# A change to a kernel

A Trainium2 kernel in raw Bass. Each change is traced through the code before it is run; then its result is given, and at the end why.

## The inputs

From the reference program:

~~~python
kernel_name = 'mk_decoder_postln_d2_seqx_r4_48f079'
~~~

The reference program's inputs, by name, type and shape:

~~~text
x: float32 [8, 256, 512]
ctx_1024: float32 [8, 256, 256]
fside_BxSx2_0: float32 [8, 256, 2]
mask_BxS2_bf1: bool [8, 256]
L0_attn_Wqkv: float32 [512, 16, 96]
L0_attn_bqkv: float32 [16, 96]
L0_attn_Wout: float32 [16, 32, 512]
L0_attn_bout: float32 [512]
L0_xattn_Wq: float32 [512, 2048]
L0_xattn_Wk: float32 [256, 1024]
L0_xattn_Wv: float32 [256, 1024]
L0_xattn_Wo: float32 [2048, 512]
L0_ffn_w1: float32 [1365, 512]
L0_ffn_w3: float32 [1365, 512]
L0_ffn_w2: float32 [512, 1365]
L1_attn_Wqa: float32 [512, 384]
L1_attn_Wqb: float32 [384, 2048]
L1_attn_Wkva: float32 [512, 192]
L1_attn_Wkvb: float32 [128, 3072]
L1_attn_Wo: float32 [2048, 512]
L1_xattn_Wq: float32 [512, 512]
L1_xattn_Wkv: float32 [256, 1024]
L1_xattn_Wout: float32 [512, 512]
L1_xattn_bout: float32 [512]
L1_ffn_w1: float32 [2048, 512]
L1_ffn_b1: float32 [2048]
L1_ffn_w2: float32 [512, 2048]
L1_ffn_b2: float32 [512]
~~~

## The kernel

This version passes the check below. Parts that the changes do not touch are left out, as marked.

~~~python
from contextlib import ExitStack
import numpy as np
import concourse.bass as bass
from concourse import mybir
ALU = mybir.AluOpType
ACT = mybir.ActivationFunctionType
AX_X = mybir.AxisListType.X
F32 = mybir.dt.float32
F32R = mybir.dt.float32r
BF16 = mybir.dt.bfloat16
I32 = mybir.dt.int32
P = 128
B, S, D = 8, 256, 512
QT = S // P
DK = D // P
# ... lines 16 to 22 left out
    def round(self, i, before=0):
# ... lines 24 to 48 left out
FIRST_STEPS = 5
NEWTON_STEPS = 10
LN_STEPS = 3 + NEWTON_STEPS + 1
def row_statistics(core, step, e, r, w, n=QT):
# ... lines 53 to 76 left out
def normalise_rows(core, step, e, r, out, w, n=QT):
# ... lines 78 to 80 left out
class Turns:
# ... lines 82 to 92 left out
    def bank(self, b, use):
        return self.numbers[b if isinstance(b, int) else 1, use] % 2
def has(b, whose):
    return not isinstance(b, int) or {"prev": b > 0, "here": b < B, "next": b < B - 1}[whose]
# ... lines 97 to 109 left out
class Room:
# ... lines 111 to 114 left out
    def ps(self, name, shape, dt=F32):
        return self.ctx.enter_context(self.nc.psum_tensor(f"{self.name}_{name}_ps", shape, dt))
# ... lines 117 to 122 left out
def opening_stage(core, wv, wo, bv, bo, x_in, xwq, xwk, xwv, xwo, ctx_T, mask_rows, kept, landing, load_ahead):
    nc = core.nc
    SH, SD = 16, 32
    H, KV, HD, CK = 16, 8, 128, 2
    QUARTERS, PER = 4, 4
# ... lines 128 to 130 left out
    PR = 3
    PARTS = 10
    FIRST, LAST = -9, HEADS + 12
    with ExitStack() as ctx:
# ... lines 135 to 143 left out
        kT = m.sb("kT", [P, 2, 2, 2, S], F32R)
# ... lines 145 to 147 left out
        nmax = m.sb("nmax", [P, PR, QT])
        p = m.sb("p", [P, PR, QT, S])
        den = m.sb("den", [P, PR, QT])
        pT = m.sb("pT", [P, 2, 2, QT, S], F32R)
# ... lines 152 to 162 left out
        a_ps = m.ps("a", [P, 2, 512])
        q_ps = m.ps("q", [P, 512])
        s_ps = m.ps("s", [P, 2, 512])
# ... lines 166 to 177 left out
        a_full, a_hi, a_out = m.sem("a_full"), m.sem("a_hi"), m.sem("a_out")
        q_full, q_hi, q_out = m.sem("q_full"), m.sem("q_hi"), m.sem("q_out")
        s_full, s_out, exped = m.sem("s_full"), m.sem("s_out"), m.sem("exped")
# ... lines 181 to 204 left out
        for g in range(QUARTERS):
            for c in range(PARTS):
                first = (-4, -4, -3, -3, -2, -2, 1, 2, 3, 4)[c] if g == 0 else PER * B * g + (-3 if c < 2 else -2 if c < 6 else 5)
                parts[first].append((g, c))
        def part(of, c):
# ... lines 210 to 218 left out
        def _(sp):
# ... lines 220 to 244 left out
            sp.wait_ge(a_full, a_at["sum", 0, 0] + 1)
# ... lines 246 to 267 left out
        def _(pool):
# ... lines 269 to 274 left out
            def add_bias(b):
                if b == 0:
                    pool.wait_ge(s0_full, 3 * 16)
                pool.wait_ge(a_full, a_at["x0", b, QT - 1] + 1)
                xb = core.x[:, b * QT:(b + 1) * QT, :]
                pool.tensor_tensor(xb, xb, bo_sb[:, :].unsqueeze(1).broadcast_to([P, QT, D]), ALU.add).then_inc(bo_in, 1)
            def split_context(u):
                pool.wait_ge(c_full, (u + 1) * 16)
                if u >= 2:
                    pool.wait_ge(a_full, a_at["v", u - 2, 0] + 1)
# ... lines 285 to 304 left out
        def _(pe):
            def a_bank(use):
                n = a_at[use]
                if n >= 2:
                    before = order[n - 2]
                    if before in out_at:
                        pe.wait_ge(a_out, out_at[before] + 1)
# ... lines 312 to 314 left out
            def summed_rows(use):
# ... lines 316 to 320 left out
                mm.then_inc(a_full, 1)
            def x_over(use, b, q):
# ... lines 323 to 329 left out
                mm.then_inc(a_full, 1)
            def first_values(use, b):
# ... lines 332 to 337 left out
                mm.then_inc(a_full, 1)
            def first_output(use, b, q):
                pe.wait_ge(a_hi, hi_at["v0", b, 0] + 1)
                pe.matmul(a_bank(use), vT[:, q * P:(q + 1) * P], wo_sum[:, :], start=True, stop=True).then_inc(a_full, 1)
            def keys(use, u):
# ... lines 343 to 352 left out
                mm.then_inc(a_full, 1)
            def values(use, u):
# ... lines 355 to 364 left out
                mm.then_inc(a_full, 1)
            def probabilities_over(use, h):
# ... lines 367 to 371 left out
                mm.then_inc(a_full, 1)
# ... lines 373 to 387 left out
            def scores(h):
                u = h // PER
                if h % PER == 0:
                    pe.wait_ge(a_out, out_at["k", u, 0] + 1)
                if h % 2 == 0:
                    pe.wait_ge(q_out, h // 2 + 1)
                if h >= 2:
                    pe.wait_ge(s_out, (h - 1) * QT)
                for q in range(QT):
                    for n, (of, by) in enumerate(PASSES):
                        mm = pe.matmul(s_ps[:, h % 2, q * S:(q + 1) * S], qT[:, of, h % 4, q * P:(q + 1) * P],
                                       kT[:, u % 2, by, h % PER // 2, :], start=(n == 0), stop=(n == 2))
                mm.then_inc(s_full, 1)
            def outputs(h):
                u, j = h // PER, h % PER // 2
                pe.wait_ge(a_out, out_at["p", h, 0] + 1)
                if h % PER == 0:
                    pe.wait_ge(a_out, out_at["v", u, 0] + 1)
# ... lines 406 to 456 left out
        def _(act):
            def high(use):
                kind, n, q = use
                at = a_at[use]
                act.wait_ge(a_full, at + 1)
                t = a_ps[:, at % 2, :]
                if kind == "p":
                    act.copy(pT[:, n % 2, 0, :, :], t.rearrange("p (k n) -> p k n", k=QT)).then_inc(a_hi, 1)
                elif kind == "k":
                    if n >= 2:
                        act.wait_ge(s_full, (n - 1) * PER)
                    act.copy(kT[:, n % 2, 0, :, :], t.rearrange("p (j n) -> p j n", j=2)).then_inc(a_hi, 1)
# ... lines 469 to 472 left out
                elif kind == "v0":
                    if n == 0:
                        act.wait_ge(summed, 3)
                    else:
                        act.wait_ge(a_full, a_at["y0", n - 1, QT - 1] + 1)
                    act.activation(vT[:, :], t[:, 0:S], ACT.Identity, bias=bv_sum[:, :]).then_inc(a_hi, 1)
                elif kind == "x0":
                    if n and q == 0:
                        act.wait_ge(a_full, a_at["v0", n - 1, 0] + 1)
# ... lines 482 to 495 left out
            for i in steps:
# ... lines 497 to 499 left out
                if 1 <= i <= HEADS:
                    h = i - 1
                    for q in range(QT):
                        act.wait_ge(s_out, h * QT + q + 1)
# ... lines 504 to 509 left out
                if i % 2 and 4 <= i < HEADS + 4:
                    pair = (i - 4) // 2
                    act.wait_ge(o_full, pair + 1)
# ... lines 513 to 516 left out
                for g, c in parts[i]:
                    if c == 0:
                        act.wait_ge(raw_kv, (g + 1) * 32)
                        if g:
                            act.wait_ge(a_full, a_at["v", g * B - 1, 0] + 1)
# ... lines 522 to 529 left out
                    act.copy(part(wh, c), part(landing, c)).then_inc(w_hi, 1)
        @block.vector
        def _(dve):
            norm = Steps(dve, norm_steps, LN_STEPS)
            first = Steps(dve, norm_steps, FIRST_STEPS)
            def low(use):
# ... lines 536 to 540 left out
                else:
                    dve.wait_ge(a_full, at + 1)
                if kind == "p":
                    of, to = t.rearrange("p (k n) -> p k n", k=QT), pT[:, n % 2, :, :, :]
                elif kind == "k":
                    of, to = t.rearrange("p (j n) -> p j n", j=2), kT[:, n % 2, :, :, :]
                elif kind == "v":
                    of, to = t.rearrange("p (k n) -> p k n", k=QT), v[:, n % 2, :, :, :]
                if kind in ("p", "k", "v"):
                    dve.tensor_tensor(to[:, 1], of, to[:, 0].bitcast(F32), ALU.subtract).then_inc(a_out, 1)
                elif kind == "y0":
# ... lines 552 to 554 left out
                    dve.tensor_tensor(xq, t, xq, ALU.add).then_inc(a_out, 1)
                else:
                    dve.tensor_copy(wo_sum[:, :], t).then_inc(a_out, 1)
# ... lines 558 to 586 left out
            for i in steps:
                if 1 <= i <= HEADS:
                    h = i - 1
                    dve.wait_ge(s_full, h + 1)
                    if h >= 2:
                        dve.wait_ge(exped, (h - 1) * QT)
                    for q in range(QT):
                        dve.tensor_tensor_reduce(ms[:, h % 2, q, :], s_ps[:, h % 2, q * S:(q + 1) * S], bias[:, h // PER % B, :],
                                                 -SCALE, 3.0e38, ALU.add, ALU.min, nmax[:, h % PR, q:q + 1]).then_inc(s_out, 1)
# ... lines 596 to 612 left out
                if i % 2 and 4 <= i < HEADS + 4:
                    pair = (i - 4) // 2
                    two = slice(2 * pair % 4, 2 * pair % 4 + 2)
                    dve.wait_ge(o_hi, pair + 1)
# ... lines 617 to 630 left out
                for b in range(B):
                    if i == PER * b - 7:
                        dve.wait_ge(a_out, out_at["y0", b, QT - 1] + 1)
# ... lines 634 to 654 left out
                for g, c in parts[i]:
                    dve.wait_ge(w_hi, g * PARTS + c + 1)
                    dve.tensor_tensor(part(wl, c), part(landing, c), part(wh, c).bitcast(F32), ALU.subtract).then_inc(w_lo, 1)
def ternary_ffn_stage(core, w1, w3, w2, count, raw, w1_full, ahead, ahead_behind):
    nc = core.nc
    FT = w1.shape[2] // P
    N = FT * DK
    RING = 3
    with ExitStack() as ctx:
# ... lines 664 to 667 left out
        MC = 4 * P
        junk = m.sb("junk", [P, MC], BF16)
        part = m.sb("part", [P, 3, N * P // MC])
# ... lines 671 to 682 left out
        a_ps = m.ps("a", [P, 2, 512])
# ... lines 684 to 690 left out
        a_full, a_hi, a_out = m.sem("a_full"), m.sem("a_hi"), m.sem("a_out")
# ... lines 692 to 697 left out
        def _(sp):
            for n, (to, of, _) in list(enumerate(flat))[1:]:
                if n == 2:
                    sp.wait_ge(tern, 1)
                sp.dma_start(to[:, :].rearrange("p (k n) -> p k n", k=of.shape[1]), of).then_inc(raw_full[n], 16)
# ... lines 703 to 714 left out
        def _(pe):
# ... lines 716 to 719 left out
            def x_over(b):
                pe.wait_ge(xs_full, b + 1)
                for q in range(QT):
                    pe.wait_ge(a_out, b * QT + q + 1)
                    for k in range(DK):
                        mm = pe.transpose(a_ps[:, q, k * P:(k + 1) * P], xs[:, q, k * P:(k + 1) * P], core.ident[:, :])
                    mm.then_inc(a_full, 1)
            def round_of(b, more):
                pe.wait_ge(a_out, b * QT + QT + QT)
# ... lines 729 to 758 left out
        def _(act):
# ... lines 760 to 767 left out
            def x_high(b):
                for q in range(QT):
                    act.wait_ge(a_full, b * QT + q + 1)
                    act.copy(xh[:, :, q * P:(q + 1) * P],
                             a_ps[:, q, :].rearrange("p (k n) -> p k n", k=DK)).then_inc(a_hi, 1)
# ... lines 773 to 785 left out
        def _(dve):
            dve.sem_inc(a_out, QT)
            dve.sem_inc(h_out, 1)
            dve.sem_inc(y_out, QT)
            for n, (of, _, to) in enumerate(flat):
                dve.wait_ge(raw_full[n], 16)
                dve.wait_ge(absed, (n + 1) * (N * P // MC))
                dve.tensor_reduce(mag[:, n:n + 1], part[:, n, :], AX_X, ALU.add).then_inc(mag_ready, 1)
# ... lines 794 to 806 left out
            def x_low(b):
                for q in range(QT):
                    dve.wait_ge(a_hi, b * QT + q + 1)
                    dve.tensor_tensor(xl[:, :, q * P:(q + 1) * P], a_ps[:, q, :].rearrange("p (k n) -> p k n", k=DK),
                                      xh[:, :, q * P:(q + 1) * P].bitcast(F32), ALU.subtract).then_inc(a_out, 1)
# ... lines 812 to 843 left out
def latent_attention_stage(core, weights, rope_cos, rope_sin):
    nc = core.nc
    H, HD, NOPE, PE_D, LORA = 16, 128, 64, 64, 128
    QL = weights["wqa"].tile.shape[2] // P
    PAIRS = H // 2
    HC = 4
    SCALE = 1.0 / float(np.sqrt(HD))
    PR = 4
# ... lines 852 to 856 left out
    with ExitStack() as ctx:
# ... lines 858 to 869 left out
        kT = m.sb("kT", [P, 4, S])
        c = m.sb("c", [P, QT, LORA])
        nmax = m.sb("nmax", [P, PR, QT])
# ... lines 873 to 879 left out
        def in_place(n, spec, **sizes):
            first = taken[0]
# ... lines 882 to 885 left out
        pT = in_place(2 * QT * S, "t q s", t=2, q=QT)
# ... lines 887 to 890 left out
        a_ps = m.ps("a", [P, 2, 512])
        s_ps = m.ps("s", [P, 2, 512])
# ... lines 893 to 897 left out
        a_full, a_out = m.sem("a_full"), m.sem("a_out")
        s_full, s_out = m.sem("s_full"), m.sem("s_out")
# ... lines 900 to 946 left out
        def _(pe):
            def a_bank(at):
                pe.wait_ge(a_out, at[0] + 1)
                return a_ps[:, at[1], :]
            def s_bank(at):
                pe.wait_ge(s_out, at[0] + 1)
                return s_ps[:, at[1], :]
            def x_over(b, at, q):
# ... lines 955 to 958 left out
                mm.then_inc(a_full, 1)
            def latents(at, x_at, j):
                if j == 0:
                    pe.wait_ge(a_out, x_at + 3)
# ... lines 963 to 968 left out
                mm.then_inc(a_full, 1)
            def latent_rows(at, q):
# ... lines 971 to 974 left out
                mm.then_inc(s_full, 1)
            def query_rows(at, l_at, chunk, q):
                if l_at is not None:
                    pe.wait_ge(a_out, l_at + 3)
# ... lines 979 to 982 left out
                mm.then_inc(s_full, 1)
            def pair_queries(b, at, j):
                if j % 2 == 0:
                    use = ("here", "rows", j // 2, QT - 1)
                    last = s_turns.at(b, use) if j else rows0_at(b)
                    pe.wait_ge(s_out, last + 3)
# ... lines 989 to 993 left out
                mm.then_inc(a_full, 1)
            def pair_keys(b, j):
                pe.wait_ge(k_out, b * PAIRS + j + 1)
                pe.matmul(k_ps[:, :], wkb_sb[:, 0, 2 * j * NOPE:2 * (j + 1) * NOPE], lT[:, QL, :],
                          start=True, stop=True).then_inc(k_full, 1)
            def pair_over(b, j):
                pair_queries(b, a_turn(b, ("here", "qT", j)), j)
                pair_keys(b, j)
            def rotated_over(b, at, q):
                if q == 0:
                    pe.wait_ge(s_out, c_at(b) + 3)
                pe.transpose(a_bank(at)[:, 0:P], pe2[:, q, :, :], core.ident[:, :]).then_inc(a_full, 1)
            def scores(b, h):
                if h % 2 == 0:
                    pe.wait_ge(a_out, a_turns.at(b, ("here", "qT", h // 2)) + 3)
                    pe.wait_ge(k_out, b * PAIRS + 1 + h // 2 + 1)
                t = s_bank(s_turn(b, ("here", "s", h, 0)))
                for q in range(QT):
                    mm = pe.matmul(t[:, q * S:q * S + (q + 1) * P], qT[:, h % 4, q * P:(q + 1) * P],
                                   kT[:, h % 4, 0:(q + 1) * P], start=True, stop=True)
                mm.then_inc(s_full, 1)
            def probabilities_over(b, h):
                pe.wait_ge(p_full, b * H + h + 1)
                t = a_bank(a_turn(b, ("here", "pT", h))).rearrange("p (k n) -> p k n", k=QT)
# ... lines 1018 to 1021 left out
                mm.then_inc(a_full, 1)
            def outputs(b, h):
                pe.wait_ge(a_out, a_turns.at(b, ("here", "pT", h)) + 3)
                if h % 2 == 0:
                    pe.wait_ge(o_out, b * PAIRS + h // 2 + 1)
                at = (h % 2) * S
                pe.matmul(o_ps[:, at:at + S], c[:, 0, :], pT[:, h % 2, 0, :], start=True, stop=False)
                mm = pe.matmul(o_ps[:, at + P:at + S], c[:, 1, :], pT[:, h % 2, 1, P:S], start=False, stop=True)
                if h % 2:
                    mm.then_inc(o_full, 1)
            def project(b, h):
                if h % 2 == 0:
                    pe.wait_ge(o_out, b * PAIRS + 1 + h // 2 + 1)
# ... lines 1035 to 1042 left out
            def round_of(b):
                for q in range(QT):
                    rotated_over(b, a_turn(b, ("here", "pe", q)), q)
                pair_over(b, 0)
                for i in range(STEPS):
                    if 1 <= i <= H:
                        scores(b, i - 1)
                    for use in s_turns.steps[i]:
                        if use[1] == "rows" and use[0] == "here":
# ... lines 1052 to 1056 left out
                    if i % 2 and (i + 1) // 2 < PAIRS:
                        pair_over(b, (i + 1) // 2)
                    if has(b, "next"):
# ... lines 1060 to 1064 left out
                        for use in s_turns.steps[i]:
                            if use[0:2] == ("next", "rows"):
# ... lines 1067 to 1074 left out
            for h in range(H):
                pe.matmul(a_bank((h, h % 2)), wvbT_sb[:, 0, h * P:(h + 1) * P], wo_sb[:, h, :],
                          start=True, stop=True).then_inc(a_full, 1)
# ... lines 1078 to 1091 left out
        def _(act):
            def bank(at):
                act.wait_ge(a_full, at[0] + 1)
                return a_ps[:, at[1], :]
            def take(at, of, n):
                t = bank(at)
                if of == "x":
                    act.copy(xT[:, :, n * P:(n + 1) * P], t.rearrange("p (k n) -> p k n", k=DK)).then_inc(a_out, 1)
                    if n == QT - 1:
                        act.sem_inc(xs_free, 1)
                elif of == "l":
                    act.copy(lT[:, n:n + 2, :], t.rearrange("p (j n) -> p j n", j=2)).then_inc(a_out, 1)
                elif of == "pe":
                    for h in range(4):
                        rows = slice(PE_D, P) if h % 2 == 0 else slice(0, PE_D)
                        cp = act.copy(kT[rows, h, n * P:(n + 1) * P], t[rows, 0:P])
                    cp.then_inc(a_out, 1)
                elif of == "qT":
                    h = 2 * n % 4
                    act.copy(qT[:, h:h + 2, :], t.rearrange("p (h n) -> p h n", h=2)).then_inc(a_out, 1)
                elif of == "pT":
                    act.copy(pT[:, n % 2, 0, :], t[:, 0:S])
                    act.copy(pT[:, n % 2, 1, P:S], t[:, S + P:2 * S]).then_inc(a_out, 1)
            def exponentials(b, h):
                act.wait_ge(s_out, s_turns.at(b, ("here", "s", h, 0)) + 3)
                for q in range(QT):
                    act.activation(p[:, h % PR, q, 0:(q + 1) * P], ms[:, h % 2, q, 0:(q + 1) * P], ACT.Exp,
                                   scale=-1.0, bias=nmax[:, h % PR, q:q + 1],
                                   accum_out=den[:, h % PR, q:q + 1]).then_inc(exped, 1)
            def pair_keys(b, j):
                act.wait_ge(k_full, b * PAIRS + j + 1)
                h = 2 * j % 4
                act.copy(kT[0:NOPE, h, :], k_ps[0:NOPE, :])
                act.copy(kT[NOPE:P, h + 1, :], k_ps[NOPE:P, :]).then_inc(k_out, 1)
            def outputs_high(b, pair):
                act.wait_ge(o_full, b * PAIRS + pair + 1)
                h = 2 * pair % 4
                act.copy(oh[:, h:h + 2, :], o_ps[:, :].rearrange("p (h n) -> p h n", h=2)).then_inc(o_hi, 1)
            def round_of(b):
                for i in range(-1, STEPS):
# ... lines 1132 to 1135 left out
                    for use in a_turns.steps[i]:
                        if has(b, use[0]):
# ... lines 1138 to 1140 left out
            act.sem_inc(a_out, 2)
            act.sem_inc(k_out, 1)
            act.sem_inc(xs_free, 1)
            for h in range(H):
                act.copy(woh[:, h, :], bank((h, h % 2))).then_inc(w_hi, 1)
            act.wait_ge(a_out, 2 + H)
# ... lines 1147 to 1154 left out
        def _(dve):
            dve.sem_inc(s_out, 2)
# ... lines 1157 to 1164 left out
            def products(of, n, q):
                co = cos[:, q, :].unsqueeze(1).broadcast_to([P, n, half])
                si = sin[:, q, :].unsqueeze(1).broadcast_to([P, n, half])
                dve.tensor_tensor(rt[:, q, 0:n, 0:half], of[:, :, 0::2], co, ALU.mult)
                dve.tensor_tensor(rt[:, q, 0:n, half:], of[:, :, 1::2], co, ALU.mult)
                dve.tensor_tensor(ru[:, q, 0:n, 0:half], of[:, :, 1::2], si, ALU.mult)
                rope.done(dve.tensor_tensor(ru[:, q, 0:n, half:], of[:, :, 0::2], si, ALU.mult))
            def sums(to, heads, q):
                dve.tensor_tensor(to[:, :, 0::2], rt[:, q, heads, 0:half], ru[:, q, heads, 0:half], ALU.subtract)
                return dve.tensor_tensor(to[:, :, 1::2], rt[:, q, heads, half:], ru[:, q, heads, half:], ALU.add)
            def latent_rows(at, q):
                dve.wait_ge(s_full, at[0] + 1)
                t = s_ps[:, at[1], :]
                dve.tensor_copy(c[:, q, :], t[:, 0:LORA])
                products(t[:, LORA:LORA + PE_D].unsqueeze(1), 1, q)
                rope.done(sums(pe2[:, q, 0:1, :], slice(0, 1), q))
                dve.tensor_copy(pe2[:, q, 1, :], pe2[:, q, 0, :]).then_inc(s_out, 1)
            def query_rows(at, chunk, q):
                dve.wait_ge(s_full, at[0] + 1)
                t = s_ps[:, at[1], :].rearrange("p (h d) -> p h d", h=HC)
                to = rows_q[:, q, chunk % 2 * HC:(chunk % 2 + 1) * HC, :]
                dve.tensor_copy(to[:, 0::2, 0:NOPE], t[:, 0::2, 0:NOPE])
                dve.tensor_copy(to[:, 1::2, PE_D:HD], t[:, 1::2, 0:NOPE])
                products(t[:, :, NOPE:HD], HC, q)
                sums(to[:, 0::2, NOPE:HD], slice(0, HC, 2), q)
                sums(to[:, 1::2, 0:PE_D], slice(1, HC, 2), q).then_inc(s_out, 1)
            def take_scores(b, at, h):
                dve.wait_ge(s_full, at[0] + 1)
# ... lines 1193 to 1195 left out
                for q in range(QT):
                    n = (q + 1) * P
                    last = dve.tensor_tensor_reduce(ms[:, h % 2, q, 0:n], s_ps[:, at[1], q * S:q * S + n],
                                                    bias[:, S - n:S], -SCALE, 3.0e38, ALU.add, ALU.min,
                                                    nmax[:, h % PR, q:q + 1])
                last.then_inc(s_out, 1)
            def finish(b, part):
                if part == 0:
# ... lines 1204 to 1208 left out
                else:
                    normalise_part(core, norm, dve, part - 1, r, lambda q: core.x[:, b * QT + q, :], w)
            def round_of(b):
                step.round(b)
                rope.round(b, ROPE_BEFORE)
                for i in range(STEPS):
# ... lines 1215 to 1226 left out
                    if has(b, "prev") and i in END_AT:
                        finish(b - 1, END_AT.index(i))
                    for use in s_turns.steps[i]:
                        if has(b, use[0]) and use[1] == "rows":
                            query_rows(s_turn(b, use), *use[2:])
                        if has(b, use[0]) and use[1] == "c":
                            latent_rows(s_turn(b, use), use[3])
                    if i >= 5 and i % 2 and i - 5 < H:
                        h = i - 5
                        dve.wait_ge(o_hi, b * PAIRS + h // 2 + 1)
                        dve.tensor_tensor(ol[:, h % 4:h % 4 + 2, :], o_ps[:, :].rearrange("p (h n) -> p h n", h=2),
                                          oh[:, h % 4:h % 4 + 2, :].bitcast(F32), ALU.subtract).then_inc(o_out, 1)
                if has(b, "next"):
                    rope.end()
                step.end()
            for h in range(H):
                dve.wait_ge(w_hi, h + 1)
                dve.tensor_tensor(wol[:, h, :], a_ps[:, h % 2, :], woh[:, h, :].bitcast(F32), ALU.subtract).then_inc(a_out, 1)
# ... lines 1245 to 1255 left out
def axial_attention_stage(core, wq, wk, wv, wo, bo, ctx_T, places):
    nc = core.nc
    H, HD, CK = 32, 16, 2
    XD = 4 * HD
    GH = 8
    G = H // GH
    PAIRS = GH // 2
    F = HD // 2
    FREQS = [float(np.float32(10000.0) ** np.float32(-j / 4)) for j in range(4)]
    QSCALE = 1.0 / float(np.sqrt(HD))
    TWO_PI = 2 * np.pi
# ... lines 1267 to 1273 stand in the diff
    XT_AT = (3, 4)
    LN_AT = (24, 26, 28)
    def head_of(n):
        return n // GH, n % GH // 2, n % 2
    with ExitStack() as ctx:
        m = Room(nc, ctx, "s4")
        wq_sb = m.sb("wq", [P, DK, D])
        wk_sb = m.sb("wk", [P, CK, D])
        wv_sb = m.sb("wv", [P, CK, D])
# ... lines 1283 to 1297 left out
        qx = m.sb("qx", [P, G, QT, GH, XD], F32R)
        kx = m.sb("kx", [P, G, QT, GH, XD], F32R)
        qTx = m.sb("qTx", [P, 2, PAIRS, S], F32R)
        qTm = m.sb("qTm", [P, 2, PAIRS, S], F32R)
        kT = m.sb("kT", [P, H // 2, S], F32R)
        v = m.sb("v", [P, QT, H, 2 * HD])
        one = m.sb("one", [P, 2, 2 * HD])
        nmax = m.sb("nmax", [P, 2, QT, GH])
        pT = m.sb("pT", [P, 2 * GH, QT, S])
        rden = m.sb("rden", [P, S])
# ... lines 1308 to 1316 stand in the diff
        table, angles, sines, fixed = m.sem("table"), m.sem("angles"), m.sem("sines"), m.sem("fixed")
        xs_full, xs_free = m.sem("xs_full"), m.sem("xs_free")
        t_full, t_out, f_full, f_out = m.sem("t_full"), m.sem("t_out"), m.sem("f_full"), m.sem("f_out")
        rot_full, x_full, x_free, x_steps = m.sem("rot_full"), m.sem("x_full"), m.sem("x_free"), m.sem("x_steps")
        a_full, a_out, max_full = m.sem("a_full"), m.sem("a_out"), m.sem("max_full")
        s_full, s_out, pv_done = m.sem("s_full"), m.sem("s_out"), m.sem("pv_done")
        o_out = m.sem("o_out")
        dve_steps, high_in, rden_in = m.sem("dve_steps"), m.sem("high_in"), m.sem("rden_in")
        block = ctx.enter_context(nc.Block())
        uses = {n: [] for n in range(H)}
        for g in range(G):
            for q in range(QT):
                n = GH * (g + 1) + 1 + q
                uses[n % H].append(("here" if n < H else "prev", "m", g, q))
                whose = "here" if g + 1 < G else "next"
                uses[GH * g + 3 + q].append((whose, "k", (g + 1) % G, q))
                uses[GH * g + 5 + q].append((whose, "q", (g + 1) % G, q))
# ... lines 1334 to 1337 left out
        for whose, of, at in (("next", "q", Q_AT), ("next", "k", K_AT), ("here", "v", V_AT), ("prev", "y", Y_AT)):
            for q, n in enumerate(at):
                uses[n].append((whose, of, q))
        f_turns = Turns(2 * QT, uses)
        shift = {"prev": -1, "here": 0, "next": 1}
        @block.sync
        def _(sp):
            sp.dma_start(pos[...], places).then_inc(pos_full, 16)
            for to, of in ((wq_sb, wq), (wk_sb, wk), (wv_sb, wv), (bo_sb, bo), (wo_sb, wo)):
                sp.dma_start(to[...], of).then_inc(w_full, 16)
# ... lines 1348 to 1351 left out
        def _(pool):
# ... lines 1353 to 1360 left out
            for e in range(2):
                for part in range(2):
                    pool.memset(one[:, e, part * HD:(part + 1) * HD], 1.0 if e == part else 0.0)
            pool.wait_ge(fixed, 1)
            n = G * QT * GH
            for rows in (qx, kx):
                rows = rows[:, :, :, :, :].rearrange("p s q h d -> p (s q h) d")
                cp = pool.tensor_copy(rows[:, :, 3 * HD + 2:XD], blank[:, 0:HD - 2].unsqueeze(1).broadcast_to([P, n, HD - 2]))
            pool.tensor_copy(rows[:, :, 3 * HD:3 * HD + 2],
                             core.ones[:, 0:2 * n].rearrange("p (n t) -> p n t", t=2)).then_inc(fixed, 1)
            step = Steps(pool, x_steps, G)
            def split(b):
                step.round(b)
                for g in range(G):
# ... lines 1375 to 1378 left out
                    heads = slice(GH * g, GH * (g + 1))
                    pool.tensor_copy(qx[:, g, :, :, 3 * HD:3 * HD + 2].rearrange("p q h d -> p (q h) d"),
                                     blank[:, 0:2].unsqueeze(1).broadcast_to([P, QT * GH, 2]))
                    for q in range(QT):
                        for which, to in enumerate((qx, kx)):
                            to = to[:, g, q, :, :].rearrange("p h (c d) -> p h c d", c=4)
                            both = rot[:, which, q, heads, :].unsqueeze(2).broadcast_to([P, GH, 2, HD])
                            high = to[:, :, 0:2, :] if which == 0 else to[:, :, 0:3:2, :]
                            cp = pool.tensor_copy(high, both)
                    step.done(cp)
                    for q in range(QT):
                        for which, to in enumerate((qx, kx)):
                            to = to[:, g, q, :, :].rearrange("p h (c d) -> p h c d", c=4)
                            low = to[:, :, 2 - which, :]
                            cp = pool.tensor_tensor(low, rot[:, which, q, heads, :], to[:, :, 0, :].bitcast(F32),
                                                    ALU.subtract)
                    cp.then_inc(x_full, 1)
                    if g == 1 and has(b, "next"):
                        rows_of(b + 1)
                step.end()
            split(0)
            for b in range(1, B - 1):
                split(b)
            split(B - 1)
        @block.tensor
        def _(pe):
            def rows_over(b, at, bank, of, g, q):
                if of == "x":
                    pe.wait_ge(xs_full, b + 1)
                elif of == "m":
# ... lines 1409 to 1417 stand in the diff
                        rows = (kx if of == "k" else qx)[:, g, q, 2 * k:2 * k + 2, :]
                        mm = pe.transpose(to.bitcast(F32R), rows, identr[:, :])
                mm.then_inc(t_full, 1)
            def project(b, at, of, q, x_at=None):
                if of == "q" and q == 0:
                    pe.wait_ge(t_out, x_at + 3)
                if of == "k" and q == 0:
                    pe.wait_ge(c_full, b * 16 + 16)
                if of == "y" and q == 0:
                    pe.wait_ge(o_out, b * G + 1 + G)
                over, weights, blocks = {"q": (xT, wq_sb, DK), "k": (cT, wk_sb, CK), "v": (cT, wv_sb, CK),
                                         "y": (oT, wo_sb, G)}[of]
                pe.wait_ge(f_out, at + 1)
                for k in range(blocks):
# ... lines 1432 to 1438 stand in the diff
                    if g:
                        pe.wait_ge(t_out, t_turns.at(b, last) + 3)
                    elif isinstance(b, int) and b == 0:
# ... lines 1442 to 1466 stand in the diff
                pe.wait_ge(o_out, b * G + g + 1)
                for e in range(2):
                    for k in range(QT):
                        for part in range(2):
                            for pair in range(PAIRS):
                                ones_or_values = one[:, e, :] if part else v[:, k, GH * g + 2 * pair + e, :]
                                mm = pe.matmul(o_ps[32 * pair:32 * pair + 32, part, :], ones_or_values,
                                               pT[:, GH * (g % 2) + 2 * pair + e, k, :],
                                               start=(e == 0 and k == 0 and part == 0),
                                               stop=(e == 1 and k == QT - 1 and part == 1))
# ... lines 1477 to 1490 stand in the diff
                            pe.wait_ge(f_out, f_turns.at(b, ("here", "v", QT - 1)) + 2)
                        outputs(b + shift[whose], (n - PV_LAG) % H // GH)
                    for use in f_turns.steps[n]:
                        if has(b, use[0]):
                            x_at = t_turns.at(b, ("next", "x", 0, QT - 1)) if use[1] == "q" else None
                            project(b + shift[use[0]], f_turns.at(b, use), *use[1:], x_at=x_at)
            for q in range(QT):
                rows_over(0, q, q % 2, "x", 0, q)
            pe.wait_ge(w_full, 5 * 16)
            for n in range(2 * QT):
# ... lines 1501 to 1509 left out
        @block.scalar
        def _(act):
            act.sem_inc(t_out, 2)
            act.sem_inc(s_out, 2)
            act.sem_inc(xs_free, 1)
            act.sem_inc(pv_done, 2)
            act.sem_inc(x_free, G)
            act.wait_ge(angles, 1)
            act.activation(sincos[:, :, :, :], ang[:, :, :, :, :].rearrange("p t n a f -> p t n (a f)"),
# ... lines 1519 to 1525 stand in the diff
                    if q == QT - 1:
                        act.sem_inc(xs_free, 1)
                elif of == "k":
                    act.copy(kT[:, PAIRS * g:PAIRS * (g + 1), cols], t).then_inc(t_out, 1)
                else:
                    act.copy((qTx if of == "q" else qTm)[:, g % 2, :, cols], t).then_inc(t_out, 1)
                    if (of, q) == ("m", QT - 1):
                        act.sem_inc(x_free, 1)
            def exponentials(b, j):
                if j % GH == 0:
                    act.wait_ge(pv_done, b * G + j // GH + 1)
                act.wait_ge(s_full, b * H + j + 1)
                act.activation(pT[:, j % (2 * GH), :, :], s_ps[:, j % 2, :].rearrange("p (k n) -> p k n", k=QT),
                               ACT.Exp).then_inc(s_out, 1)
            def steps_of(b):
                for n in range(H):
                    for use in t_turns.steps[n]:
                        if has(b, use[0]):
                            rows_over(t_turns.at(b, use), t_turns.bank(b, use), *use[1:])
                    whose = "prev" if n < LAG else "here"
                    if has(b, whose):
                        exponentials(b + shift[whose], (n - LAG) % H)
            for q in range(QT):
                rows_over(q, q % 2, "x", 0, q)
            act.wait_ge(fixed, 2)
            for n in range(2 * QT):
                rows_over(QT + n, n % 2, "kq"[n // QT], 0, n % QT)
# ... lines 1553 to 1558 left out
        def _(dve):
            dve.sem_inc(f_out, 1)
            dve.sem_inc(a_out, 2)
# ... lines 1562 to 1584 left out
            def rotate(b, at, j):
# ... lines 1586 to 1599 left out
                to = rot[:, which, q, :, :]
                dve.tensor_tensor(to[:, :, 0::2], rt[:, q, :, 0:F], ru[:, q, :, 0:F], ALU.subtract)
                dve.tensor_tensor(to[:, :, 1::2], rt[:, q, :, F:HD], ru[:, q, :, F:HD], ALU.add).then_inc(rot_full, 1)
# ... lines 1603 to 1608 left out
                dve.tensor_copy(v[:, q, 1::2, HD:2 * HD], t[:, 1::2, :]).then_inc(f_out, 1)
                if q == QT - 1:
                    dve.sem_inc(c_free, 1)
            def sums(b, at, q):
                if q == 0:
                    step.round(b)
                dve.wait_ge(f_full, at + 1)
                dve.tensor_tensor(r[:, q, :], f_ps[:, :], bo_sb[:, :], ALU.add).then_inc(f_out, 1)
                dve.wait_ge(f_out, at + 2)
                step.done(dve.tensor_tensor(r[:, q, :], r[:, q, :], core.x[:, b * QT + q, :], ALU.add))
# ... lines 1619 to 1625 stand in the diff
                    high, low = qx[:, g, :, :, 3 * HD], qx[:, g, :, :, 3 * HD + 1]
                    dve.tensor_copy(high, nmax[:, g % 2, :, :]).then_inc(high_in, 1)
                    dve.wait_ge(high_in, b * G + g + 1)
                    dve.tensor_tensor(low, nmax[:, g % 2, :, :], high.bitcast(F32), ALU.subtract).then_inc(max_full, 1)
            def sums_of_outputs(b, g):
                dve.wait_ge(pv_done, b * G + 2 + g + 1)
                dve.reciprocal(rden[:, :], o_ps[:, 1, :]).then_inc(rden_in, 1)
            def scaled_outputs(b, g):
                dve.wait_ge(rden_in, b * G + g + 1)
                dve.tensor_tensor(oT[:, g, :], o_ps[:, 0, :], rden[:, :], ALU.mult).then_inc(o_out, 1)
            def steps_of(b):
                for n in range(H):
                    if has(b, "here"):
                        greatest(b, n)
                    for whose, of, q in f_turns.steps[n - 1] if n else []:
                        if has(b, whose):
                            at = f_turns.at(b, (whose, of, q))
# ... lines 1643 to 1648 left out
                    for at, take in ((OUT_LAG, sums_of_outputs), (OUT_LAG + 1, scaled_outputs)):
                        whose = "prev" if n < at else "here"
                        if n % 8 == at % 8 and has(b, whose):
                            take(b + shift[whose], (n - at) % H // 8)
                    if has(b, "prev"):
# ... lines 1654 to 1669 left out
def quantised_ffn_stage(core, w1, b1, w2, b2):
    nc = core.nc
    INNER = w1.shape[2]
    IK = INNER // P
    IC = INNER // 512
    EPS_RMS, EPS_Q = 1e-6, 1e-5
    N = DK * IK
# ... lines 1677 to 1681 left out
    with ExitStack() as ctx:
# ... lines 1683 to 1686 left out
        part = m.sb("part", [P, 2, N])
# ... lines 1688 to 1705 left out
        a_ps = m.ps("a", [P, 2, 1024], BF16)
        v_ps = m.ps("v", [P, 4, 512])
        y_ps = m.ps("y", [P, 2, 512])
# ... lines 1709 to 1713 left out
        a_full, a_out = m.sem("a_full"), m.sem("a_out")
# ... lines 1715 to 1719 left out
        a_turns = Turns(QT, {0: [("prev", "h", q, half) for q in range(QT) for half in range(2)],
# ... lines 1721 to 1725 left out
        def _(sp):
            for n, (of, _, k) in enumerate(sources):
                half = slice(n % 2 * k, n % 2 * k + k)
# ... lines 1729 to 1733 left out
        def _(pe):
            def rows_over(at, bank, of, q, half):
                pe.wait_ge(a_out, at + 1)
                rows, n = (hq, IK // 2) if of == "h" else (xq, DK)
                for k in range(n):
                    c = (half * n + k) * P
                    mm = pe.transpose(a_ps[:, bank, k * P:(k + 1) * P], rows[:, q, c:c + P], core.identb[:, :])
                mm.then_inc(a_full, 1)
            def x_over_next(b):
                if has(b, "next"):
                    for q in range(QT):
                        pe.wait_ge(xq_full, (b + 2) * QT + q + 1)
                        use = ("next", "x", q, 0)
                        rows_over(a_turns.at(b, use), a_turns.bank(b, use), *use[1:])
# ... lines 1748 to 1754 left out
            def gelus_over(b, q):
                pe.wait_ge(hq_full, (b - 1) * QT + q + 1)
                for half in range(2):
                    use = ("prev", "h", q, half)
                    rows_over(a_turns.at(b, use), a_turns.bank(b, use), *use[1:])
            def second_product(b, q):
                pe.wait_ge(a_out, a_turns.at(b, ("prev", "h", q, 1)) + 3)
# ... lines 1762 to 1765 left out
            def round_of(b):
                if has(b, "here"):
                    pe.wait_ge(a_out, x_over(b, QT - 1) + 3)
                for q in range(QT):
                    if has(b, "here"):
                        first_product(b, q)
                    if has(b, "prev"):
# ... lines 1773 to 1775 left out
                if has(b, "prev"):
# ... lines 1777 to 1795 left out
        def _(act):
            def rows_over(at, bank, of, q, half):
                act.wait_ge(a_full, at + 1)
                if of == "h":
                    act.copy(hqT[:, q, 8 * half:8 * half + 8, :],
                             a_ps[:, bank, :].rearrange("p (k n) -> p k n", k=8)).then_inc(a_out, 1)
                else:
                    act.copy(xqT[:, q, :, :], a_ps[:, bank, 0:D].rearrange("p (k n) -> p k n", k=DK)).then_inc(a_out, 1)
            def signs(n):
                _, to, k = sources[n]
                act.wait_ge(raw_full[n], 16)
                half = slice(n % 2 * k, n % 2 * k + k)
                act.activation(to[:, half, :], raw[n][:, :].rearrange("p (k n) -> p k n", k=k),
                               ACT.Sign).then_inc(signed, 1)
            def round_of(b):
                late = [("prev", "h", q, half) for q in range(QT) for half in range(2)] if has(b, "prev") else []
                if has(b, "here"):
                    for n in range(H_USES):
# ... lines 1814 to 1818 left out
                        if n == FIRST_EVAC and late:
                            for use in late[:2]:
                                rows_over(a_turns.at(b, use), a_turns.bank(b, use), *use[1:])
                            late = late[2:]
                if has(b, "here"):
# ... lines 1824 to 1827 left out
                for use in late:
                    rows_over(a_turns.at(b, use), a_turns.bank(b, use), *use[1:])
# ... lines 1830 to 1832 left out
                if has(b, "next"):
                    for q in range(QT):
                        use = ("next", "x", q, 0)
                        rows_over(a_turns.at(b, use), a_turns.bank(b, use), *use[1:])
                if has(b, "here"):
# ... lines 1838 to 1840 left out
            act.sem_inc(a_out, 2)
# ... lines 1842 to 1856 left out
        def _(pool):
            def x_bounded(b):
                for q in range(QT):
                    if not isinstance(b, int) or b > 0:
                        pool.wait_ge(a_full, x_over(b - 1, q) + 1)
# ... lines 1862 to 1875 left out
        def _(dve):
# ... lines 1877 to 1889 left out
            def magnitudes(j):
# ... lines 1891 to 1896 left out
                dve.tensor_reduce(mag[:, j:j + 1], part[:, j, :], AX_X, ALU.add).then_inc(mag_ready, 1)
# ... lines 1898 to 1968 left out
def decoder_kernel(nc, a, out):
    with ExitStack() as ctx:
# ... lines 1971 to 1975 left out
        core = Core(nc, x, ident, identb, ones, waits)
        def rows(name):
# ... lines 1978 to 1982 left out
        with ExitStack() as one:
            lw = {"wqb": Weight(nc, one, "l1_wqb", [P, 3, 16 * P], rows("l1_wqb"))}
            raw1 = lw["wqb"].tile[...].rearrange("p k n -> p (k n)")[:, 0:raw_n]
            def load_w1(sp):
                sp.dma_start(raw1.rearrange("p (k n) -> p k n", k=D // P), rows("l0_w1T")).then_inc(w1_full, 16)
# ... lines 1988 to 2049 left out
~~~

## The check

Each version is built for the chip and then run in the instruction-level simulator with its race detector on. The run must end, and the outputs must be finite and agree with the reference within bounds. A version can fail by a data race, a semaphore race, a deadlock, NaN or inf, wrong values, a read of memory that it has not written, or a refusal by the build. The simulator fills memory that was never written with NaN and refuses most reads of bytes that still belong to an earlier tile. The race detector takes semaphore waits and drains, with what follows from them, as order. Queue order serves between TensorE's matmuls and transposes, except in the row-tile case below; on another engine it does not order a compute instruction's write after an earlier compute instruction's read, whatever the distance. It also counts as data races, when nothing orders them, two engines on one PSUM bank and 32-partition quadrant, reads included; two matmuls from different row tiles of one tiling mode into one bank and quadrant; and two Pool instructions in which different Q7 cores both read or both write the same 16 partitions, the cores being counted from each operand's start partition. A wait on an engine's compute instruction covers its earlier compute instructions. Most reads of SBUF or PSUM bytes last written under another tensor's name are refused, padding included.

## Change 1, to the kernel above

~~~diff
--- before.py
+++ after.py
@@ -1267,7 +1267,7 @@
     C1 = 6.28125
     C2 = float(np.float32(TWO_PI - C1))
     PI_BELOW = 3.1415925
-    LAG = GH + 4
+    LAG = GH + 3
     PV_LAG = LAG + GH + 2
     OUT_LAG = PV_LAG + 1
     Q_AT, K_AT, V_AT, Y_AT = (8, 11), (19, 21), (15, 16), (18, 20)
@@ -1308,9 +1308,9 @@
         oT = m.sb("oT", [P, G, S])
         r = m.sb("r", [P, QT, D])
         w = m.norm_tiles()
-        t_ps = m.ps("t", [P, 2, 512])
+        t_ps = m.ps("t", [P, 512])
         f_ps = m.ps("f", [P, 512])
-        a_ps = m.ps("a", [P, 2, 512])
+        a_ps = m.ps("a", [P, 3, 512])
         s_ps = m.ps("s", [P, 2, 512])
         o_ps = m.ps("o", [P, 2, S])
         w_full, pos_full, c_full, c_free = m.sem("w_full"), m.sem("pos_full"), m.sem("c_full"), m.sem("c_free")
@@ -1409,9 +1409,9 @@
                     pe.wait_ge(max_full, b * G + g + 1)
                 else:
                     pe.wait_ge(x_full, b * G + g + 1)
-                pe.wait_ge(t_out, at + 1)
+                pe.wait_ge(t_out, at + 2)
                 for k in range(4):
-                    to = t_ps[:, bank, k * P:(k + 1) * P]
+                    to = t_ps[:, k * P:(k + 1) * P]
                     if of == "x":
                         mm = pe.transpose(to, xs[:, q, k * P:(k + 1) * P], core.ident[:, :])
                     else:
@@ -1432,7 +1432,7 @@
                     mm = pe.matmul(f_ps[:, :], over[:, k, q * P:(q + 1) * P], weights[:, k, :],
                                    start=(k == 0), stop=(k == blocks - 1))
                 mm.then_inc(f_full, 1)
-            def greatest(b, n):
+            def greatest_wait(b, n):
                 g, pair, e = head_of(n)
                 if n % GH == 0:
                     last = ("here", "q", g, QT - 1) if g else ("next", "q", g, QT - 1)
@@ -1442,25 +1442,27 @@
                         pe.wait_ge(t_out, 3 * QT + 2)
                     else:
                         pe.wait_ge(t_out, t_turns.at(b - 1, last) + 3)
-                pe.wait_ge(a_out, b * H + n + 2)
-                for q in range(QT):
-                    for e in range(2):
-                        rows = slice(XD * e, XD * (e + 1))
-                        mm = pe.matmul(a_ps[:, e, q * S:(q + 1) * S], qTx[rows, g % 2, pair, q * P:(q + 1) * P],
-                                       kT[rows, PAIRS * g + pair, :], start=True, stop=True)
-                        if q == QT - 1:
-                            mm.then_inc(a_full, 1)
-            def scores(b, whose, n):
+                pe.wait_ge(a_out, max(b * H + n, 1))
+            def scores_wait(b, whose, n):
                 g, pair, e = head_of(n)
                 if n % GH == 0:
                     pe.wait_ge(t_out, t_turns.at(b, (whose if g == G - 1 else "here", "m", g, QT - 1)) + 3)
-                pe.wait_ge(s_out, (b + shift[whose]) * H + n + 2)
-                for k in range(QT):
-                    for e in range(2):
+                pe.wait_ge(s_out, (b + shift[whose]) * H + n + 1)
+            def products(b, n, j):
+                for part in range(QT):
+                    if n is not None:
+                        g, pair, e = head_of(n)
                         rows = slice(XD * e, XD * (e + 1))
-                        mm = pe.matmul(s_ps[:, e, k * S:(k + 1) * S], kT[rows, PAIRS * g + pair, k * P:(k + 1) * P],
+                        mm = pe.matmul(a_ps[:, (b * H + n) % 3, part * S:(part + 1) * S], qTx[rows, g % 2, pair, part * P:(part + 1) * P],
+                                       kT[rows, PAIRS * g + pair, :], start=True, stop=True)
+                        if part == QT - 1:
+                            mm.then_inc(a_full, 1)
+                    if j is not None:
+                        g, pair, e = head_of(j)
+                        rows = slice(XD * e, XD * (e + 1))
+                        mm = pe.matmul(s_ps[:, j % 2, part * S:(part + 1) * S], kT[rows, PAIRS * g + pair, part * P:(part + 1) * P],
                                        qTm[rows, g % 2, pair, :], start=True, stop=True)
-                        if k == QT - 1:
+                        if part == QT - 1:
                             mm.then_inc(s_full, 1)
             def outputs(b, g):
                 pe.wait_ge(s_out, b * H + 2 + GH * (g + 1))
@@ -1477,14 +1479,15 @@
                 mm.then_inc(pv_done, 1)
             def steps_of(b):
                 for n in range(H):
-                    if n % 2 == 0 and has(b, "here"):
-                        greatest(b, n)
+                    whose = "prev" if n < LAG else "here"
+                    if has(b, whose):
+                        scores_wait(b, whose, (n - LAG) % H)
+                    if has(b, "here"):
+                        greatest_wait(b, n)
+                    products(b, n if has(b, "here") else None, (n - LAG) % H if has(b, whose) else None)
                     for use in t_turns.steps[n]:
                         if has(b, use[0]):
                             rows_over(b + shift[use[0]], t_turns.at(b, use), t_turns.bank(b, use), *use[1:])
-                    whose = "prev" if n < LAG else "here"
-                    if n % 2 == 0 and has(b, whose):
-                        scores(b, whose, (n - LAG) % H)
                     whose = "prev" if n < PV_LAG else "here"
                     if n % GH == PV_LAG % GH and has(b, whose):
                         if whose == "here" and n == PV_LAG:
@@ -1519,7 +1522,7 @@
                            ACT.Sin).then_inc(sines, 1)
             def rows_over(at, bank, of, g, q):
                 act.wait_ge(t_full, at + 1)
-                t = t_ps[:, bank, :].rearrange("p (k n) -> p k n", k=4)
+                t = t_ps[:, :].rearrange("p (k n) -> p k n", k=4)
                 cols = slice(q * P, (q + 1) * P)
                 if of == "x":
                     act.copy(xT[:, :, cols], t).then_inc(t_out, 1)
@@ -1619,7 +1622,7 @@
             def greatest(b, n):
                 g, pair, e = head_of(n)
                 dve.wait_ge(a_full, b * H + n + 1)
-                dve.tensor_reduce(nmax[:, g % 2, :, 2 * pair + e], a_ps[:, n % 2, :].rearrange("p (q k) -> p q k", q=QT),
+                dve.tensor_reduce(nmax[:, g % 2, :, 2 * pair + e], a_ps[:, (b * H + n) % 3, :].rearrange("p (q k) -> p q k", q=QT),
                                   AX_X, ALU.max, negate=True).then_inc(a_out, 1)
                 if n % GH == GH - 1:
                     dve.wait_ge(a_out, b * H + 2 + n + 1)
~~~

### Trace

1. Hunks in order.
- `LAG` 12 to 11; `PV_LAG` becomes 21, `OUT_LAG` 22.
- `t_ps` shrinks to one bank, `a_ps` grows to three.
- PE `rows_over`: waits `t_out >= at + 2`, writes the single `t_ps`.
- `greatest` becomes `greatest_wait`, ending in `a_out >= max(b * H + n, 1)`.
- `scores` becomes `scores_wait`, ending in `s_out >= (b + shift) * H + n + 1`.
- New `products(b, n, j)`: one head into `a_ps[:, (b*H+n) % 3]`, one into `s_ps[:, j % 2]`.
- PE `steps_of`: waits and `products` at every n, ahead of the `t_turns` uses.
- ACT `rows_over` reads the single `t_ps`.
- DVE `greatest` reads `a_ps[:, (b*H+n) % 3]`.

2. PSUM space. t 1 + f 1 + a 3 + s 2 + o 1 (2 × 256 fp32 = 2 KiB) = 8 banks, the eight the chip has.

3. `t_ps`. `t_out` starts at 2; the copy of use `at` leaves it at `at + 3`. PE use `at` waits `at + 2`, the copy of use `at - 1`. For `at = 0` the value 2 is the preset. ACT waits `t_full >= at + 1` before reading. One bank alternates cleanly.

4. `a_ps` against DVE. With N = b·32 + n, `a_out` starts at 2 and the read of head N leaves N + 3. The PE waits `a_out >= N`, the read of head N − 3, the last user of bank N % 3. N = 0 waits 1, N = 1 waits 1, N = 2 waits 2, N = 3 waits 3 (head 0 read). N = 255 waits 255, head 252, bank 0 in both. DVE waits `a_full >= N + 1`, raised once per head at `part == QT - 1`. PE and DVE stay on different banks. `max` needs an integer b; the round drivers (lines 1501 to 1509) are left out, so a symbolic b is not judged.

5. Row tiles in `a_ps`. `rows = slice(XD * e, XD * (e + 1))` with XD = 64 and e = n % 2: even heads use array rows 0 to 63, odd heads 64 to 127. Heads N − 3 and N share a bank and have opposite parity, so different row tiles write one bank. The Trainium skill, "PSUM — Partial Sum Buffer", states that different row tiles need software synchronisation on one bank. The chain exists: matmul N − 3 raises `a_full`, DVE waits, reads, raises `a_out` to N, PE waits. Heads N − 1 and N − 2 sit in the other two banks.

6. `s_ps`. J = (b + shift)·32 + j; `s_out` starts at 2, the exponential of J leaves J + 3. The wait `J + 1` is the exponential of J − 2, same bank j % 2, same row tile j % 2. At J = 0 the wait is 1, preset; at J = 2 it is 3. ACT waits `s_full >= J + 1`. Within a step the `a_ps` and `s_ps` matmuls use opposite row tiles (LAG is odd) but different tensors and banks.

7. Does `scores_wait` now precede the transpose it waits for? Group g starts at j = 8g, step n = 8g + 11. The "m" uses stand at `GH * (g + 1) + 1 + q` = 8g + 9 and 8g + 10, earlier on the PE queue. ACT copies them at the same steps, before the exponential of that step. For g = 3: j = 24 gives n = 35, step 3 of the next round, `whose = "prev"`; the uses fall at 33 % 32 = 1 and 2 as "prev". For g = 2, j = 16 is step 27, "here"; j = 21 to 23 run as "prev" but carry no `t_out` wait. `whose if g == G - 1 else "here"` names the right key in all four groups. The margin is one step and holds.

8. Cycle around "m". PE step 8g + 9 waits `max_full`, from DVE `greatest` at n = 8g + 7, needing PE `products` at 8g + 7. `greatest_wait` at 8g + 8 waits for the "q" copy at step 8(g−1) + 6. DVE step n needs PE step n and `f_full` from step n − 1; PE step n needs DVE head n − 3. PE at step n needs the exponential of J − 2, ACT step n − 2, and the single `t_ps` needs the ACT copy of the previous use, which follows only ACT work of earlier steps. Every wait points backwards.

9. `kT` overwrite in the next round. ACT copies "next" k group 0 at steps 27, 28; scores of group 0 ended at step 7 + 11 = 18, earlier on the PE queue than the transpose that raises `t_full`. "here" k for group g + 1 is copied at 8g + 3; the old scores of group g + 1 ran at steps up to 8(g+1) + 7 + 11 of the previous round. Group 3: j = 31 at step 42 − 32 = 10, copy at step 19. Group 2: j = 23 at step 2, copy at 11. Group 1: step 26, copy at 3 of the next round. All covered by `t_full`.

10. `qTm` and `qTx`. `qTm[:, g % 2]` is written at 8g + 9; group g − 2 is read last at 8(g−2) + 18 = 8g + 2. `qTx[:, (g+1) % 2]` is written at 8g + 5; group g − 1 was read up to 8g − 1. Both readers precede the transposes on PE.

11. `outputs`. Runs at n % 8 = 21 % 8 = 5: g = 0 at 21, g = 1 at 29, g = 2 at 5 and g = 3 at 13 of the next round. It waits `s_out >= b*H + 2 + 8(g+1)`, the exponential of j = 8g + 7 at step 8g + 18, three steps earlier as before. At n = 21 it waits for the v copy, `f_out >= at + 2`; V_AT (15, 16) lies earlier, and DVE handles it at step 17. The v overwrite at DVE steps 16, 17 follows `f_full` from PE step 15, after the g = 3 outputs at 13. `o_out >= b*G + g + 1` needs `scaled_outputs` of g − 1, at DVE step 8(g−1) + 23 = 8g + 15, before 8g + 21. `n % 8 == at % 8` with at = 22, 23 gives steps 22, 30, 6, 14 and 23, 31, 7, 15. `project` "y" at 18 needs g = 3 scaled at 15. `oT[:, 0]` is rewritten at DVE step 23 after `pv_done` from PE step 21, which follows the y matmuls at 18 and 20; the wait on the later matmul covers them.

12. `pT` reuse. ACT at j = 8g (step 8g + 11) waits `pv_done >= b*G + g + 1`, preset 2, so outputs of g − 2, at step 8g + 5. The distance is unchanged.

13. Ambiguous increments. `a_full` and `s_full` come only from PE, `a_out` from DVE, `s_out` and `t_out` from ACT, each in queue order. In the closing round `products` gets n = None and j for n < 11: j = 21 to 31, and "here" covered 0 to 20, so all 32 heads are scored once. With both None it emits nothing.

14. Weighing. No unordered access, cycle or value change follows from the printed lines; bank indices agree between writer and reader. The riskiest new access is the `a_ps` matmul into bank N % 3 from the opposite row tile to head N − 3, closed by `pe.wait_ge(a_out, max(b * H + n, 1))`. The open point is the unseen round drivers: `range(1, B - 1)` in the Pool block suggests integer b, while the `isinstance(b, int)` tests allow otherwise, where `max` would fail at build. The forecast is a pass.

Verdict before the run: it passes the check (chance of passing: 77 in 100).

### Result

The version passed the check. It also gave the right result on a Trainium2 chip.

## Why change 1 passed

A near version failed with a data race:

~~~text
PsumBankConflict: PSUM bank conflict (core 0): DVE READ(s4_a_ps) and the earlier PE WRITE(s4_a_ps) both use PSUM bank 3, partitions 0-31, and nothing orders them: the earlier instruction is PE instruction #9630 and engine DVE is only synchronized with PE instructions through #9629.
Prior Instruction I-22779 :  PE Matmult wait:S[s4_a_out]>=2 out=[dt.float32@s4_a_ps_set+256:[[1024, 128], [1, 256]]] in=[dt.float32r@s4_kT_set:[[4096, 64], [1, 256]], dt.float32r@s4_qTx_set+128:[[2048, 64], [1, 128]]] start_tensor_calc=True stop_tensor_calc=True tile_size=(64, 128) tile_position=(0, 0) 
[cut]
~~~

From that version to this one (the hunks that bear on the fault; 5 others are left out):

~~~diff
--- before.py
+++ after.py
@@ -1309,7 +1309,7 @@
         r = m.sb("r", [P, QT, D])
         w = m.norm_tiles()
-        t_ps = m.ps("t", [P, 2, 512])
+        t_ps = m.ps("t", [P, 512])
         f_ps = m.ps("f", [P, 512])
-        a_ps = m.ps("a", [P, 2, 512])
+        a_ps = m.ps("a", [P, 3, 512])
         s_ps = m.ps("s", [P, 2, 512])
         o_ps = m.ps("o", [P, 2, S])
@@ -1443,22 +1443,26 @@
                     else:
                         pe.wait_ge(t_out, t_turns.at(b - 1, last) + 3)
-                for q in range(QT):
-                    pe.wait_ge(a_out, b * H + n + q + 1)
-                    for e in range(2):
-                        rows = slice(XD * e, XD * (e + 1))
-                        mm = pe.matmul(a_ps[:, e, q * S:(q + 1) * S], qTx[rows, g % 2, pair, q * P:(q + 1) * P],
-                                       kT[rows, PAIRS * g + pair, :], start=True, stop=True)
-                    mm.then_inc(a_full, 1)
-            def scores(b, whose, n):
+                pe.wait_ge(a_out, max(b * H + n, 1))
+            def scores_wait(b, whose, n):
                 g, pair, e = head_of(n)
                 if n % GH == 0:
                     pe.wait_ge(t_out, t_turns.at(b, (whose if g == G - 1 else "here", "m", g, QT - 1)) + 3)
-                for k in range(QT):
-                    pe.wait_ge(s_out, (b + shift[whose]) * H + n + k + 1)
-                    for e in range(2):
+                pe.wait_ge(s_out, (b + shift[whose]) * H + n + 1)
+            def products(b, n, j):
+                for part in range(QT):
+                    if n is not None:
+                        g, pair, e = head_of(n)
                         rows = slice(XD * e, XD * (e + 1))
-                        mm = pe.matmul(s_ps[:, e, k * S:(k + 1) * S], kT[rows, PAIRS * g + pair, k * P:(k + 1) * P],
+                        mm = pe.matmul(a_ps[:, (b * H + n) % 3, part * S:(part + 1) * S], qTx[rows, g % 2, pair, part * P:(part + 1) * P],
+                                       kT[rows, PAIRS * g + pair, :], start=True, stop=True)
+                        if part == QT - 1:
+                            mm.then_inc(a_full, 1)
+                    if j is not None:
+                        g, pair, e = head_of(j)
+                        rows = slice(XD * e, XD * (e + 1))
+                        mm = pe.matmul(s_ps[:, j % 2, part * S:(part + 1) * S], kT[rows, PAIRS * g + pair, part * P:(part + 1) * P],
                                        qTm[rows, g % 2, pair, :], start=True, stop=True)
-                    mm.then_inc(s_full, 1)
+                        if part == QT - 1:
+                            mm.then_inc(s_full, 1)
             def outputs(b, g):
                 pe.wait_ge(s_out, b * H + 2 + GH * (g + 1))
@@ -1534,6 +1539,6 @@
                     act.wait_ge(pv_done, b * G + j // GH + 1)
                 act.wait_ge(s_full, b * H + j + 1)
-                first, k = j % (2 * GH) // 2 * 2, j % 2
-                act.activation(pT[:, first:first + 2, k, :], s_ps[:, :, k * S:(k + 1) * S], ACT.Exp).then_inc(s_out, 1)
+                act.activation(pT[:, j % (2 * GH), :, :], s_ps[:, j % 2, :].rearrange("p (k n) -> p k n", k=QT),
+                               ACT.Exp).then_inc(s_out, 1)
             def steps_of(b):
                 for n in range(H):
@@ -1618,5 +1623,5 @@
                 g, pair, e = head_of(n)
                 dve.wait_ge(a_full, b * H + n + 1)
-                dve.tensor_reduce(nmax[:, g % 2, n % 2, 2 * pair:2 * pair + 2], a_ps[:, :, n % 2 * S:(n % 2 + 1) * S],
+                dve.tensor_reduce(nmax[:, g % 2, :, 2 * pair + e], a_ps[:, (b * H + n) % 3, :].rearrange("p (q k) -> p q k", q=QT),
                                   AX_X, ALU.max, negate=True).then_inc(a_out, 1)
                 if n % GH == GH - 1:
~~~

The exposed place is `a_ps`, which PE writes while DVE reads. The deciding rule is in the Trainium skill, "PSUM — Partial Sum Buffer": two engines collide on one bank and quadrant even at different columns. The message agrees.

The near version splits each bank by column. `a_full` rises after q = 0, and DVE then reads `a_ps[:, :, n % 2 * S:(n % 2 + 1) * S]`, both banks. For q = 1, `pe.wait_ge(a_out, b * H + n + q + 1)` asks for 2 at head 0, which the preset already meets. That is I-22779: `a_out>=2`, output offset 256, `qTx` offset 128, PE #9630, one past the #9629 that DVE had waited for.

The starting kernel has the same matmul, protected by `b * H + n + 2`, the increment at `q == QT - 1` and a one-bank read.

Here head N = b·32 + n owns bank N % 3, `a_full` rises only at `part == QT - 1`, and DVE reads that bank alone. While DVE reads head N, `a_out` is N + 2, so `pe.wait_ge(a_out, max(b * H + n, 1))` admits heads up to N + 2, in the other two banks. The near version's `s_ps[:, :, k * S:(k + 1) * S]` likely conflicts likewise (not run); here ACT reads `s_ps[:, j % 2, :]`.

The trace in hindsight. Step 4 decided it: one bank per head, reuse held by `a_out >= N`. Step 14 named the row-tile reuse as riskiest; the near failure was PE against DVE.

Step 8 has one false number: "at 8g + 8 waits for the "q" copy at step 8(g−1) + 6". That step opens group g + 1, whose last "q" use stands at 8g + 6, still earlier.

Steps 7 to 10 assumed that the left-out construction of `t_turns` follows `uses`. Step 11 assumed an unprinted `o_out` preset of 1. The result settles the doubt of steps 4 and 14: `max` builds under the left-out round drivers.

To carry over. When a change redistributes matmul outputs over PSUM banks, take the semaphore value that holds during each read, list the matmuls whose waits it already admits, presets included, and check that none writes the bank and quadrant being read, even at other columns.
